# A change to a kernel

A Trainium2 kernel in Tile for eight cores. Each change is traced through the code before it is run; then its result is given, and at the end why.

## The inputs

From the reference program:

~~~python
kernel_name = 'mk_adaln_d1_jaxref_r8_ef8d47'
~~~

The reference program's inputs, by name, type and shape, before any split over the cores:

~~~text
L0_attn_x: bfloat16 [16, 256, 128]
L0_attn_inW_f: bfloat16 [512, 128]
L0_attn_convW_f: bfloat16 [256, 1, 4]
L0_attn_convB_f: bfloat16 [256]
L0_attn_xpW_f: bfloat16 [40, 256]
L0_attn_dtW_f: bfloat16 [256, 8]
L0_attn_dtB_f: bfloat16 [256]
L0_attn_Alog_f: bfloat16 [256, 16]
L0_attn_Dp_f: bfloat16 [256]
L0_attn_outW_f: bfloat16 [128, 256]
L0_attn_inW_b: bfloat16 [512, 128]
L0_attn_convW_b: bfloat16 [256, 1, 4]
L0_attn_convB_b: bfloat16 [256]
L0_attn_xpW_b: bfloat16 [40, 256]
L0_attn_dtW_b: bfloat16 [256, 8]
L0_attn_dtB_b: bfloat16 [256]
L0_attn_Alog_b: bfloat16 [256, 16]
L0_attn_Dp_b: bfloat16 [256]
L0_attn_outW_b: bfloat16 [128, 256]
L0_ffn_router_w: bfloat16 [8, 128]
L0_ffn_w1: bfloat16 [8, 128, 256]
L0_ffn_w2: bfloat16 [8, 256, 128]
L0_c: bfloat16 [16, 128]
L0_wmod: bfloat16 [128, 768]
~~~

## The kernel

This version passes the check below.

~~~python
from concourse import mybir
import concourse.bass as bass
AF = mybir.ActivationFunctionType
ALU = mybir.AluOpType
BF = mybir.dt.bfloat16
F32 = mybir.dt.float32
U32 = mybir.dt.uint32
def input_shard_spec():
    ax = ("core_a", "core_b", "hbm")
    return {"L0_attn_x": (ax, None, None), "L0_c": (ax, None)}
def kernel(tc, ins, outs):
    nc = tc.nc
    I = {k[3:]: v for k, v in ins.items()}
    out = outs[0]
    S = ("f", "b")
    W = lambda name, s: I[f"attn_{name}_{s}"]
    with tc.sbuf_pool(name="const", bufs=1) as cp, \
            tc.sbuf_pool(name="work", bufs=1) as wp, \
            tc.tile_pool(name="scratch", bufs=1, space=bass.MemoryType.DRAM) as dp, \
            tc.tile_pool(name="psum", bufs=2, space=bass.MemoryType.PSUM) as pp:
        def big(name):
            return pp.tile([128, 1024], F32, name=name, tag="big")
        def acc(name):
            return pp.tile([128, 512], F32, name=name, tag="acc")
        def misc(name):
            return pp.tile([128, 512], F32, name=name, tag="misc")
        def k1(shape, dt, name):
            return wp.tile(shape, dt, name=name, tag="k1", bufs=14)
        with tc.manual_schedule():
            body(nc, tc, I, S, W, out, cp, wp, dp, big, acc, misc, k1)
def body(nc, tc, I, S, W, out, cp, wp, dp, big, acc, misc, k1):
    crow = cp.tile([2, 128], BF, name="crow")
    rowsA = cp.tile([4, 128], BF, name="rowsA")
    rowsB = cp.tile([8, 128], BF, name="rowsB")
    x_sb = cp.tile([128, 4, 128], BF, name="x_sb")
    cw = cp.tile([128, 4, 4], BF, name="cw")
    wmod = cp.tile([128, 768], BF, name="wmod")
    al = cp.tile([128, 4, 16], BF, name="al")
    w1 = cp.tile([128, 8, 256], BF, name="w1")
    w2 = cp.tile([128, 16, 128], BF, name="w2")
    rw = cp.tile([8, 128], BF, name="rw")
    inw, xpn, dtn, own = {}, {}, {}, {}
    for s in S:
        inw[s] = k1([128, 4, 128], BF, f"inw_{s}")
        xpn[s] = cp.tile([40, 256], BF, name=f"xpn_{s}")
        dtn[s] = cp.tile([128, 2, 8], BF, name=f"dtn_{s}")
        own[s] = cp.tile([128, 256], BF, name=f"own_{s}")
    def ld_cw(eng, i):
        eng.dma_start(out=cw[:, 2 * i:2 * i + 2, :],
                      in_=W("convW", S[i])[:, :, :].rearrange("(c p) o k -> p c (o k)", p=128))
    def ld_row(eng, t, r, ap):
        eng.dma_start(out=t[r:r + 2, :], in_=ap.rearrange("(c p) -> c p", c=2))
    def ld_inw(s):
        nc.sync.dma_start(out=inw[s][:], in_=W("inW", s)[:, :].rearrange("(c p) d -> p c d", p=128))
    def ld_small(i):
        s = S[i]
        nc.sync.dma_start(out=xpn[s][:], in_=W("xpW", s)[:, :])
        nc.sync.dma_start(out=dtn[s][:], in_=W("dtW", s)[:, :].rearrange("(c p) r -> p c r", p=128))
        nc.sync.dma_start(out=al[:, 2 * i:2 * i + 2, :], in_=W("Alog", s)[:, :].rearrange("(c p) n -> p c n", p=128))
    nc.sync.dma_start(out=x_sb[:].rearrange("p (b j) d -> p b (j d)", b=2),
                      in_=I["attn_x"][:, :, :].rearrange("b (p j) d -> p b (j d)", j=2))
    nc.sync.dma_start(out=crow[:], in_=I["c"][:, :])
    ld_cw(nc.sync, 0)
    ld_inw("f")
    nc.sync.dma_start(out=wmod[:], in_=I["wmod"][:, :])
    ld_small(0)
    ld_inw("b")
    ld_cw(nc.sync, 1)
    ld_small(1)
    for r, (nm, s) in enumerate((("convB", "b"), ("dtB", "b"), ("Dp", "f"), ("Dp", "b"))):
        ld_row(nc.sync, rowsB, 2 * r, W(nm, s)[:])
    for s in S:
        nc.sync.dma_start(out=own[s][:], in_=W("outW", s)[:, :])
    nc.sync.dma_start(out=rw[:], in_=I["ffn_router_w"][:, :])
    ones = cp.tile([128, 128], F32, name="ones")
    nc.vector.memset(ones[:], 1.0)
    ident = cp.tile([128, 128], BF, name="ident")
    identf = cp.tile([128, 128], F32, name="identf")
    for t in (ident, identf):
        nc.gpsimd.affine_select(t[:], ones[:], pattern=[[1, 128]], compare_op=ALU.is_equal,
                                fill=0.0, base=0, channel_multiplier=-1)
    ld_row(nc.gpsimd, rowsA, 0, W("convB", "f")[:])
    ld_row(nc.gpsimd, rowsA, 2, W("dtB", "f")[:])
    warm = cp.tile([128, 512], BF, name="warm")
    nc.vector.memset(warm[:], 0.0)
    hpad = cp.tile([128, 2, 262], BF, name="hpad")
    nc.vector.memset(hpad[:, :, 0:3], 0.0)
    nc.vector.memset(hpad[:, :, 259:262], 0.0)
    nhalf = cp.tile([128, 4], F32, name="nhalf")
    nc.vector.memset(nhalf[:], -0.5)
    ebase = cp.tile([128, 8], F32, name="ebase")
    nc.vector.memset(ebase[:], 2.718281828459045)
    xpT, dtT = {}, {}
    for s in S:
        xpT[s] = cp.tile([128, 2, 48], BF, name=f"xpT_{s}")
        dtT[s] = cp.tile([8, 256], BF, name=f"dtT_{s}")
        nc.vector.memset(xpT[s][:, :, 24:32], 0.0)
    pw = big("ps_warm")
    psm = pw[:, 512:536]
    def warmup(n, w=512):
        for _ in range(n):
            nc.tensor.matmul(pw[:, 0:w], lhsT=warm[:, 0:128], rhs=warm[:, 0:w], start=True, stop=True)
    warmup(5)
    diagc = {0: None, 1: None}
    for i in range(2):
        diagc[i] = wp.tile([128, 2, 4, 128], BF, name=f"diagc{i}", tag="k2", bufs=2)
    def mk_diagc(i, cs):
        for c in cs:
            nc.gpsimd.affine_select(diagc[i][:, c, :, :], cw[:, 2 * i + c, :].unsqueeze(2).to_broadcast([128, 4, 128]),
                                    pattern=[[0, 4], [1, 128]], compare_op=ALU.is_equal,
                                    fill=0.0, base=0, channel_multiplier=-1)
    csil = cp.tile([128, 2], F32, name="csil")
    ps = misc("ps_c")
    nc.tensor.matmul(ps[:, 0:2], lhsT=crow[:], rhs=ident[0:2, 0:2], start=True, stop=True)
    nc.scalar.activation(csil[:], ps[:, 0:2], AF.Silu)
    cwf = cp.tile([128, 4], F32, name="cwf")
    mk_diagc(0, (0,))
    st = wp.tile([128, 4, 6], F32, name="st")
    mv = wp.tile([128, 4, 2], F32, name="mv")
    ve = wp.tile([128, 4], F32, name="ve")
    rstd = wp.tile([128, 4], F32, name="rstd")
    cs3 = cp.tile([128, 3, 2], BF, name="cs3")
    cr = wp.tile([128, 2, 2], F32, name="cr")
    xh = wp.tile([128, 4, 128], BF, name="xh")
    def stat(j):
        nc.vector.bn_stats(st[:, j, :], x_sb[:, j, :])
    def aggr(j):
        nc.vector.bn_aggr(mv[:, j, :], st[:, j, :])
    def rstd_b(b):
        sl = slice(2 * b, 2 * b + 2)
        nc.vector.tensor_scalar_add(ve[:, sl], mv[:, sl, 1], 1e-5)
        nc.gpsimd.tensor_tensor(rstd[:, sl], ve[:, sl], nhalf[:, 0:2], ALU.pow)
    def ln_x(q):
        nc.vector.tensor_scalar(xh[:, q, :], x_sb[:, q, :], mv[:, q, 0:1], rstd[:, q:q + 1], ALU.subtract, ALU.mult)
    stat(0)
    stat(1)
    aggr(0)
    nc.vector.tensor_copy(cwf[:], cw[:, 1, :])
    for k in range(4):
        nc.scalar.activation(diagc[0][:, 1, k, :], ident[:], AF.Copy, scale=cwf[:, k:k + 1])
    aggr(1)
    nc.vector.tensor_copy(cs3[:, 0, :], csil[:])
    rstd_b(0)
    nc.vector.tensor_sub(cr[:, 0, :], csil[:], cs3[:, 0, :])
    stat(2)
    nc.vector.tensor_copy(cs3[:, 1, :], cr[:, 0, :])
    stat(3)
    nc.vector.tensor_sub(cr[:, 1, :], cr[:, 0, :], cs3[:, 1, :])
    aggr(2)
    nc.vector.tensor_copy(cs3[:, 2, :], cr[:, 1, :])
    aggr(3)
    ln_x(0)
    rstd_b(1)
    ln_x(1)
    mk_diagc(1, (0, 1))
    mod = cp.tile([128, 16], F32, name="mod")
    sc1 = cp.tile([128, 4], F32, name="sc1")
    sa = lambda b: mod[:, b:b + 1]
    sb = lambda b: mod[:, 6 + b:7 + b]
    def mod_mm(js, psm=psm):
        for j in js:
            for k in range(3):
                nc.tensor.matmul(psm[:, 2 * j:2 * j + 2], lhsT=wmod[:, 128 * j:128 * j + 128], rhs=cs3[:, k, :],
                                 start=(k == 0), stop=(k == 2))
    cxw = {}
    zwt = cp.tile([128, 2, 256], BF, name="zwt")
    zw = {s: zwt[:, i, :] for i, s in enumerate(S)}
    for s in S:
        cxw[s] = cp.tile([128, 2, 4, 128], BF, name=f"cxw_{s}")
    def prep_conv(i, c, eng):
        s = S[i]
        ps = acc("ps_cx")
        nc.tensor.matmul(ps[:], lhsT=inw[s][:, c, :], rhs=diagc[i][:, c, :, :].rearrange("p k e -> p (k e)"),
                         start=True, stop=True)
        eng(cxw[s][:, c, :, :].rearrange("p k e -> p (k e)"), ps[:])
    def prep_small(i, eng, pool):
        ps = pool("ps_xp")
        small_mm(i, ps)
        small_cp(i, eng, ps)
    def small_mm(i, ps):
        s = S[i]
        for c in range(2):
            nc.tensor.matmul(ps[:, 40 * c:40 * c + 40], lhsT=xpn[s][:, 128 * c:128 * c + 128],
                             rhs=ident[0:40, 0:40], start=True, stop=True)
        for c in range(2):
            nc.tensor.matmul(ps[0:8, 128 + 128 * c:256 + 128 * c], lhsT=dtn[s][:, c, :], rhs=ident[:],
                             start=True, stop=True)
    def small_cp(i, eng, ps):
        s = S[i]
        pv = ps[:, 0:80].rearrange("p (c e) -> p c e", c=2)
        eng(xpT[s][:, :, 0:24], pv[:, :, 0:24])
        eng(xpT[s][:, :, 32:48], pv[:, :, 24:40])
        eng(dtT[s][:], ps[0:8, 128:384])
    def ln_T(b, ps):
        for j in range(2):
            nc.tensor.matmul(ps[:, 128 * j:128 * j + 128], lhsT=xh[:, 2 * b + j, :], rhs=ident[:], start=True, stop=True)
    def ln_h(b, ps):
        nc.vector.tensor_scalar(hpad[:, b, 3:259].rearrange("p (t j) -> p j t", j=2),
                                ps[:, 0:256].rearrange("p (j t) -> p j t", j=2),
                                sc1[:, b:b + 1], sa(b), ALU.mult, ALU.add)
    vecA = mod[:, 12:16]
    vecB = cp.tile([128, 8], F32, name="vecB")
    convB = lambda i, c: vecA[:, c:c + 1] if i == 0 else vecB[:, c:c + 1]
    dtB = lambda i, c: vecA[:, 2 + c:3 + c] if i == 0 else vecB[:, 2 + c:3 + c]
    Dp = lambda i, c: vecB[:, 4 + 2 * i + c:5 + 2 * i + c]
    warmup(2)
    prep_conv(0, 0, nc.scalar.copy)
    warmup(1, 128)
    mod_mm((0, 1))
    ps0 = misc("ps_xT")
    ln_T(0, ps0)
    nc.vector.tensor_scalar_add(sc1[:, 0:2], psm[:, 2:4], 1.0)
    nc.vector.tensor_copy(mod[:, 0:4], psm[:, 0:4])
    ln_h(0, ps0)
    prep_conv(0, 1, nc.scalar.copy)
    mod_mm((2, 3, 4, 5))
    nc.tensor.matmul(psm[:, 12:16], lhsT=rowsA[:], rhs=ident[0:4, 0:4], start=True, stop=True)
    nc.scalar.copy(mod[:, 4:16], psm[:, 4:16])
    ln_x(2)
    ln_x(3)
    u, sz, delta, duT, dtt, dB, cbc, ct, Bt = {}, {}, {}, {}, {}, {}, {}, {}, {}
    for s in S:
        for c in range(2):
            u[s, c] = cp.tile([128, 512], BF, name=f"u_{s}{c}")
            delta[s, c] = cp.tile([128, 512], F32, name=f"delta_{s}{c}")
            sz[s, c] = cp.tile([128, 512], BF, name=f"sz_{s}{c}")
        dtt[s] = cp.tile([8, 512], BF, name=f"dtt_{s}")
        ct[s] = cp.tile([48, 512], BF, name=f"ct_{s}")
        Bt[s] = cp.tile([128, 4, 16], BF, name=f"Bt_{s}")
    def bsl(bs):
        return slice(256 * bs[0], 256 * bs[-1] + 256)
    def u_mm(i, c, bs, ps):
        s = S[i]
        for n, b in enumerate(bs):
            for k in range(4):
                o = k if s == "f" else 6 - k
                nc.tensor.matmul(ps[:, 256 * n:256 * n + 256], lhsT=cxw[s][:, c, k, :], rhs=hpad[:, b, o:o + 256],
                                 start=(k == 0), stop=(k == 3))
    def u_silu(i, c, bs, ps):
        nc.scalar.activation(u[S[i], c][:, bsl(bs)], ps[:, 0:256 * len(bs)], AF.Silu, bias=convB(i, c))
    def z_mm(s, c, ps):
        nc.tensor.matmul(ps[:], lhsT=zw[s][:, 128 * c:128 * c + 128], rhs=hpad[:, :, 3:259], start=True, stop=True)
    def z_silu(s, c, ps):
        nc.scalar.activation(sz[s, c][:], ps[:], AF.Silu)
    def dc_mm(s, bs, ps):
        for c in range(2):
            nc.tensor.matmul(ps[0:48, 0:256 * len(bs)], lhsT=xpT[s][:, c, :], rhs=u[s, c][:, bsl(bs)],
                             start=(c == 0), stop=(c == 1))
    def dtt_cp(s, bs, ps, eng):
        eng(dtt[s][:, bsl(bs)], ps[0:8, 0:256 * len(bs)])
    def ct_cp(s, bs, ps, eng=nc.vector.tensor_copy):
        eng(ct[s][32:48, bsl(bs)], ps[32:48, 0:256 * len(bs)])
    def c_bcast(s, b, split):
        cd = dp.tile([16, 256], BF, name=f"cd_{s}{b}")
        nc.sync.dma_start(out=cd[:], in_=ct[s][32:48, 256 * b:256 * b + 256])
        cbc[s, b] = cp.tile([128, 16, 256], BF, name=f"cbc_{s}{b}", tag="cbc", bufs=3)
        n = 16 // split
        for g in range(split):
            nc.sync.dma_start(out=cbc[s, b][:, n * g:n * g + n, :],
                              in_=cd[n * g:n * g + n, :].unsqueeze(0).to_broadcast([128, n, 256]))
    def B_mm(s, bs, ps):
        for b in bs:
            for k in range(2):
                q = 2 * b + k
                for c in range(2):
                    nc.tensor.matmul(ps[:, 16 * q:16 * q + 16], lhsT=u[s, c][:, 128 * q:128 * q + 128],
                                     rhs=xpT[s][:, c, 8:24], start=(c == 0), stop=(c == 1))
    def B_cp(s, bs, ps):
        q = slice(2 * bs[0], 2 * bs[-1] + 2)
        nc.vector.tensor_copy(Bt[s][:, q, :].rearrange("p a n -> p (a n)"), ps[:, 16 * q.start:16 * q.stop])
    def B_diag(s, b, split):
        for k in range(2):
            dB[s, 2 * b + k] = cp.tile([128, 16, 128], BF, name=f"dB_{s}{2 * b + k}", tag="dB", bufs=6)
        n = 16 // split
        for g in range(split):
            for k in range(2):
                nc.gpsimd.affine_select(dB[s, 2 * b + k][:, n * g:n * g + n, :],
                                        Bt[s][:, 2 * b + k, n * g:n * g + n].unsqueeze(2).to_broadcast([128, n, 128]),
                                        pattern=[[0, n], [1, 128]], compare_op=ALU.is_equal,
                                        fill=0.0, base=0, channel_multiplier=-1)
    def dt_mm(s, c, bs, ps):
        nc.tensor.matmul(ps[:, 0:256 * len(bs)], lhsT=dtT[s][:, 128 * c:128 * c + 128], rhs=dtt[s][:, bsl(bs)],
                         start=True, stop=True)
    def sp_act(i, c, bs, ps):
        nc.scalar.activation(delta[S[i], c][:, bsl(bs)], ps[:, 0:256 * len(bs)], AF.Softplus, bias=dtB(i, c))
    def du_mul(s, b, cs=(0, 1), r=None):
        r = [] if r is None else r
        for c in cs:
            d = wp.tile([128, 256], BF, name=f"du{c}", tag=f"du{c}", bufs=2)
            nc.vector.tensor_mul(d[:], delta[s, c][:, 256 * b:256 * b + 256], u[s, c][:, 256 * b:256 * b + 256])
            r.append(d)
        return r
    def du_Tc(s, b, c, du, eng, ps):
        duT[s, b, c] = cp.tile([128, 2, 128], BF, name=f"duT_{s}{b}{c}")
        for k in range(2):
            nc.tensor.matmul(ps[:, 128 * k:128 * k + 128], lhsT=du[:, 128 * k:128 * k + 128], rhs=ident[:],
                             start=True, stop=True)
        eng(duT[s, b, c][:].rearrange("p a d -> p (a d)"), ps[:, 0:256])
    def du_T(s, b, du, eng, ps):
        t = cp.tile([128, 2, 2, 128], BF, name=f"duT_{s}{b}")
        for c in range(2):
            for k in range(2):
                nc.tensor.matmul(ps[:, 256 * c + 128 * k:256 * c + 128 * k + 128],
                                 lhsT=du[c][:, 128 * k:128 * k + 128], rhs=ident[:], start=True, stop=True)
            duT[s, b, c] = t[:, c, :, :]
        eng(t[:].rearrange("p c a d -> p (c a d)"), ps[:])
    A = cp.tile([128, 4, 16], F32, name="A")
    ea = wp.tile([128, 4, 16], F32, name="ea")
    A0 = cp.tile([128, 8], F32, name="A0")
    def mk_A0():
        e0 = wp.tile([128, 8], F32, name="e0")
        nc.gpsimd.tensor_tensor(e0[:], ebase[:], al[:, 0, 0:8], ALU.pow)
        nc.gpsimd.tensor_scalar(A0[:], e0[:], -1.0, None, ALU.mult)
    def mk_A():
        nc.scalar.activation(ea[:], al[:], AF.Exp)
        nc.scalar.activation(A[:], ea[:], AF.Copy, scale=-1.0)
    vcopy = nc.vector.tensor_copy
    hg = cp.tile([128, 2, 2], F32, name="hg")
    gt = wp.tile([128, 4, 2, 2], F32, name="gt")
    g_ = mod[:, 0:12].rearrange("p (h s) -> p h s", h=2)[:, :, 4:6]
    for c in range(2):
        ps = acc("ps_u")
        u_mm(0, c, (0,), ps)
        u_silu(0, c, (0,), ps)
        if c == 0:
            ps1 = misc("ps_xT")
            ln_T(1, ps1)
            nc.vector.tensor_scalar(gt[:, 0, :, :], g_, 0.0, 2.0, ALU.is_ge, ALU.mult)
            nc.vector.tensor_scalar_add(sc1[:, 2:4], mod[:, 8:10], 1.0)
            ln_h(1, ps1)
    psf = misc("ps_xp")
    small_mm(0, psf)
    nc.vector.tensor_copy(xpT["f"][:, :, 0:24], psf[:, 0:80].rearrange("p (c e) -> p c e", c=2)[:, :, 0:24])
    nc.vector.tensor_copy(xpT["f"][:, :, 32:48], psf[:, 0:80].rearrange("p (c e) -> p c e", c=2)[:, :, 24:40])
    vcopy(dtT["f"][:], psf[0:8, 128:384])
    nc.vector.tensor_scalar_add(gt[:, 1, :, :], gt[:, 0, :, :], -1.0)
    mk_A0()
    psu = [acc("ps_u1"), acc("ps_u1")]
    for c in range(2):
        u_mm(0, c, (1,), psu[c])
    psb = misc("ps_B")
    B_mm("f", (0,), psb)
    B_cp("f", (0,), psb)
    nc.vector.tensor_mul(gt[:, 2, :, :], g_, gt[:, 1, :, :])
    B_diag("f", 0, 4)
    for c in range(2):
        u_silu(0, c, (1,), psu[c])
    psd0 = misc("ps_dc")
    dc_mm("f", (0,), psd0)
    dtt_cp("f", (0,), psd0, vcopy)
    nc.vector.scalar_tensor_tensor(gt[:, 3, :, :], gt[:, 2, :, :], 0.25, gt[:, 1, :, :], ALU.max, ALU.mult)
    psc = [acc("ps_cxb"), acc("ps_cxb")]
    def cxb_mm(c):
        nc.tensor.matmul(psc[c][:], lhsT=inw["b"][:, c, :], rhs=diagc[1][:, c, :, :].rearrange("p k e -> p (k e)"),
                         start=True, stop=True)
    def cxb_cp(c):
        vcopy(cxw["b"][:, c, :, :].rearrange("p k e -> p (k e)"), psc[c][:])
    cxb_mm(0)
    psd1 = misc("ps_dc")
    dc_mm("f", (1,), psd1)
    dtt_cp("f", (1,), psd1, vcopy)
    ct_cp("f", (0,), psd0)
    c_bcast("f", 0, 4)
    nc.vector.tensor_scalar_mul(hg[:], gt[:, 3, :, :], 0.5)
    cxb_mm(1)
    cxb_cp(0)
    pst = [big("ps_dt"), misc("ps_dt")]
    for c in range(2):
        dt_mm("f", c, (0, 1), pst[c])
        sp_act(0, c, (0, 1), pst[c])
    psb = misc("ps_B")
    B_mm("f", (1,), psb)
    ct_cp("f", (1,), psd1)
    du0 = du_mul("f", 0, (0,))
    B_cp("f", (1,), psb)
    du_Tc("f", 0, 0, du0[0], vcopy, acc("ps_duT"))
    cxb_cp(1)
    c_bcast("f", 1, 1)
    nc.sync.dma_start(out=w1[:], in_=I["ffn_w1"][:, :, :].rearrange("e d f -> d e f"))
    nc.sync.dma_start(out=w2[:], in_=I["ffn_w2"][:, :, :].rearrange("e (c p) d -> p (e c) d", p=128))
    du1 = du_mul("f", 1, (0,))
    groups = [(i, c, g) for i in range(2) for c in range(2) for g in range(4)]
    SEQ = [(0, 0), (1, 0), (0, 1), (2, 0), (1, 1), (3, 0), (2, 1), (4, 0), (3, 1), (5, 0), (6, 0), (4, 1), (7, 0)]
    SEQ += [(q, 0) for q in range(8, 16)] + [(q, 1) for q in (5, 6, 7)] + [(q, 1) for q in range(8, 16)]
    ON_DVE = {1, 10, 20, 31}
    NOW = {20, 31}
    dA, pbs, hs, hcs, yps, yg = {}, {}, {}, {}, {}, {}
    dgD = cp.tile([128, 4, 128], BF, name="dgD")
    halves = []
    def exps(q, bs, ks=range(4)):
        i, c, g = groups[q]
        s = S[i]
        if (q, bs[0]) not in dA:
            if len(bs) == 2:
                t = wp.tile([128, 2, 4, 256], F32, name="dA", tag="dA", bufs=6)
            else:
                if not halves:
                    p = wp.tile([128, 2, 4, 256], F32, name="dA", tag="dA", bufs=6)
                    halves.extend([p[:, 0:1, :, :], p[:, 1:2, :, :]])
                t = halves.pop(0)
            rc = 0 if s == "f" else 255
            nc.vector.memset(t[:, :, :, rc:rc + 1], 0.0)
            for n, b in enumerate(bs):
                dA[q, b] = t[:, n, :, :]
            dA["t", q, bs[0]] = t
        t = dA["t", q, bs[0]]
        lo = 1 if s == "f" else 0
        src = delta[s, c][:].rearrange("p (b t) -> p b t", b=2)
        for k in ks:
            nc.scalar.activation(t[:, :, k, lo:lo + 255], src[:, bs[0]:bs[-1] + 1, lo:lo + 255], AF.Exp,
                                 scale=A0[:, 4 * g + k:4 * g + k + 1] if q < 2 else
                                 A[:, 2 * i + c, 4 * g + k:4 * g + k + 1])
    def dbu(k):
        q, b = SEQ[k]
        i, c, g = groups[q]
        s = S[i]
        pb = big("ps_dbu")
        pbs[k] = pb
        pv = pb[:].rearrange("p (n t) -> p n t", n=4)
        for h in range(2):
            for k_ in range(2):
                nc.tensor.matmul(pv[:, 2 * h:2 * h + 2, 128 * k_:128 * k_ + 128],
                                 lhsT=duT[s, b, c][:, k_, :],
                                 rhs=dB[s, 2 * b + k_][:, 4 * g + 2 * h:4 * g + 2 * h + 2, :], start=True, stop=True)
    def scan(k):
        q, b = SEQ[k]
        s = S[groups[q][0]]
        pb = pbs[k]
        h_ = wp.tile([128, 1024], BF, name="h_", tag="h_", bufs=3)
        hs[k] = h_
        a_ = dA[q, b].rearrange("p n t -> p (n t)")
        nsp = 4 if k in (0, 13) else 1
        for m in range(nsp):
            sl = slice(1024 // nsp * m, 1024 // nsp * (m + 1))
            if s == "f":
                nc.vector.tensor_tensor_scan(h_[:, sl], a_[:, sl], pb[:, sl], 0.0, ALU.mult, ALU.add)
            else:
                nc.vector.tensor_tensor_scan(h_[:, sl][:, ::-1], a_[:, sl][:, ::-1], pb[:, sl][:, ::-1], 0.0,
                                             ALU.mult, ALU.add)
    def hc(k):
        q, b = SEQ[k]
        i, c, g = groups[q]
        hcs[k] = wp.tile([128, 1024], BF, name="hc", tag="hc", bufs=4)
        eng = nc.vector if k in ON_DVE else nc.gpsimd
        cv = cbc[S[i], b][:, 4 * g:4 * g + 4, :].rearrange("p n t -> p (n t)")
        for sl in ((slice(0, 512), slice(512, 1024)) if k == 31 else (slice(0, 1024),)):
            eng.tensor_mul(hcs[k][:, sl], hs[k][:, sl], cv[:, sl])
    def ysum(k):
        q, b = SEQ[k]
        i, c, g = groups[q]
        if g == 0:
            yps[b] = acc("ps_y")
            nc.tensor.matmul(yps[b][:, 0:256], lhsT=dgD[:, 2 * i + c, :], rhs=u[S[i], c][:, 256 * b:256 * b + 256],
                             start=True, stop=False)
        nc.tensor.matmul(yps[b][:, 0:256], lhsT=ident[:], rhs=warm[:, 0:256], start=False, stop=False)
        for m in range(4):
            nc.tensor.matmul(yps[b][:, 0:256], lhsT=ident[:], rhs=hcs[k][:, 256 * m:256 * m + 256],
                             start=False, stop=(g == 3 and m == 3))
    def ygate(k):
        q, b = SEQ[k]
        i, c, g = groups[q]
        if g == 3:
            yg[b, i, c] = wp.tile([128, 256], BF, name=f"yg{b}{i}{c}")
            nc.vector.tensor_mul(yg[b, i, c][:], yps[b][:, 0:256], sz[S[i], c][:, 256 * b:256 * b + 256])
    exps(0, (0,))
    dbu(0)
    psz = acc("ps_zw")
    for i, s in enumerate(S):
        for c in range(2):
            nc.tensor.matmul(psz[:, 256 * i + 128 * c:256 * i + 128 * c + 128], lhsT=inw[s][:, 2 + c, :], rhs=ident[:],
                             start=True, stop=True)
    psw = misc("ps_w")
    small_mm(1, psw)
    nc.tensor.matmul(psw[:, 400:408], lhsT=rowsB[:], rhs=ident[0:8, 0:8], start=True, stop=True)
    nc.scalar.copy(zwt[:].rearrange("p s e -> p (s e)"), psz[:])
    small_cp(1, nc.scalar.copy, psw)
    nc.scalar.copy(vecB[:], psw[:, 400:408])
    exps(1, (0,))
    du_Tc("f", 1, 0, du1[0], nc.scalar.copy, misc("ps_duT"))
    B_diag("f", 1, 2)
    exps(0, (1,))
    mk_A()
    exps(2, (0, 1))
    dga = cp.tile([128, 2, 128], BF, name="dga")
    owT = cp.tile([128, 2, 2, 2, 128], BF, name="owT")
    gbb = cp.tile([128, 3, 128], F32, name="gbb")
    rhg = cp.tile([128, 1], F32, name="rhg")
    rT = cp.tile([128, 8], F32, name="rT")
    iota8 = cp.tile([128, 8], F32, name="iota8")
    def bg_gates():
        nc.gpsimd.affine_select(dga[:], hg[:, 0, :].unsqueeze(2).to_broadcast([128, 2, 128]),
                                pattern=[[0, 2], [1, 128]], compare_op=ALU.is_equal,
                                fill=0.0, base=0, channel_multiplier=-1)
        nc.gpsimd.iota(iota8[:], pattern=[[1, 8]], base=0, channel_multiplier=0, allow_small_or_imprecise_dtypes=True)
    def bg_ow(i):
        ps = misc("ps_ow")
        for c in range(2):
            nc.tensor.matmul(ps[:, 256 * c:256 * c + 256], lhsT=own[S[i]][:, 128 * c:128 * c + 128],
                             rhs=dga[:].rearrange("p b o -> p (b o)"), start=True, stop=True)
        nc.scalar.copy(owT[:, :, i, :, :].rearrange("p b c o -> p c b o"),
                       ps[:].rearrange("p (c b o) -> p c b o", c=2, b=2))
    def bg_dg():
        keep["dg"] = wp.tile([128, 3, 128], F32, name="dg")
        nc.vector.reciprocal(rhg[:], hg[:, 1, 1:2])
        for b in range(3):
            nc.scalar.activation(keep["dg"][:, b, :], identf[:], AF.Copy, scale=hg[:, 1, b:b + 1] if b < 2 else rhg[:])
    def bg_gb():
        dg = keep["dg"]
        ps = misc("ps_gb")
        nc.tensor.matmul(ps[:, 0:384], lhsT=ones[:], rhs=dg[:].rearrange("p b o -> p (b o)"), start=True, stop=True)
        nc.tensor.matmul(ps[:, 384:392], lhsT=rw[:], rhs=ident[0:8, 0:8], start=True, stop=True)
        nc.scalar.copy(gbb[:].rearrange("p b o -> p (b o)"), ps[:, 0:384])
        nc.scalar.copy(rT[:], ps[:, 384:392])
    T = {0: {}, 1: {}}
    units = [(i, c) for i in range(2) for c in range(2)]
    def t_o(b, units, ps):
        for j in range(2):
            if units[0] == (0, 0):
                nc.tensor.matmul(ps[j][:, 0:128], lhsT=ident[:], rhs=x_sb[:, 2 * b + j, :], start=True, stop=False)
            for i, c in units:
                nc.tensor.matmul(ps[j][:, 0:128], lhsT=yg[b, i, c][:].rearrange("p (t j) -> p j t", j=2)[:, j, :],
                                 rhs=owT[:, b, i, c, :], start=False, stop=((i, c) == (1, 1)))
    def t_x1(b, ps):
        t = T[b]
        st2 = wp.tile([128, 2, 6], F32, name=f"st2_{b}")
        mv2 = wp.tile([128, 2, 2], F32, name=f"mv2_{b}")
        ve2 = wp.tile([128, 2], F32, name=f"ve2_{b}")
        rs2 = wp.tile([128, 2], F32, name=f"rs2_{b}")
        for j in range(2):
            nc.vector.bn_stats(st2[:, j, :], ps[j][:, 0:128])
        for j in range(2):
            nc.vector.bn_aggr(mv2[:, j, :], st2[:, j, :])
        nc.vector.tensor_scalar_add(ve2[:], mv2[:, :, 1], 1e-5)
        nc.gpsimd.tensor_tensor(rs2[:], ve2[:], nhalf[:, 0:2], ALU.pow)
        t["mv2"], t["rs2"], t["pso"] = mv2, rs2, ps
        if b == 0:
            x1 = t["x1"] = k1([128, 2, 128], F32, f"x1_{b}")
            for j in range(2):
                nc.scalar.copy(x1[:, j, :], ps[j][:, 0:128])
            t_xh2(b)
        else:
            t["x1c"] = k1([128, 2, 128], F32, "x1c")
            for j in range(2):
                nc.vector.tensor_scalar(t["x1c"][:, j, :], ps[j][:, 0:128], mv2[:, j, 0:1], None, ALU.subtract)
            t["x1g"] = k1([128, 2, 128], F32, "x1g")
            nc.vector.tensor_mul(t["x1g"][:], t["psot"][:].rearrange("p (j n) -> p j n", j=2)[:, :, 0:128],
                                 gbb[:, 2, :].unsqueeze(1).to_broadcast([128, 2, 128]))
    def t_xh2(b):
        t = T[b]
        xh2 = t["xh2"] = k1([128, 2, 128], F32, f"xh2_{b}")
        for j in range(2):
            nc.gpsimd.tensor_scalar(xh2[:, j, :], t["x1"][:, j, :], t["mv2"][:, j, 0:1], t["rs2"][:, j:j + 1],
                                    ALU.subtract, ALU.mult)
    def t_h2(b):
        t = T[b]
        ps = [misc("ps_hT"), misc("ps_hT")]
        h2f = t["h2f"] = k1([128, 256], F32, f"h2f_{b}")
        h2 = t["h2"] = wp.tile([128, 256], BF, name=f"h2_{b}")
        def h2a(o, j):
            nc.scalar.activation(o[:, 128 * j:128 * j + 128], ps[j][:, 0:128], AF.Identity,
                                 scale=sc1[:, 2 + b:3 + b], bias=sb(b))
        def h2v(o, p):
            nc.vector.tensor_scalar(o, p, sc1[:, 2 + b:3 + b], sb(b), ALU.mult, ALU.add)
        if b == 0:
            for j in range(2):
                nc.tensor.transpose(ps[j][:, 0:128], t["xh2"][:, j, :], identf[:])
            for o in (h2, h2f):
                for j in range(2):
                    h2a(o, j)
        else:
            xhb = k1([128, 2, 128], BF, "xhb")
            xh2 = k1([128, 2, 128], F32, "xh2_1")
            nc.vector.tensor_scalar(xhb[:, 0, :], t["x1c"][:, 0, :], t["rs2"][:, 0:1], None, ALU.mult)
            nc.scalar.activation(xhb[:, 1, :], t["x1c"][:, 1, :], AF.Copy, scale=t["rs2"][:, 1:2])
            for j in range(2):
                nc.tensor.matmul(ps[j][:, 0:128], lhsT=xhb[:, j, :], rhs=ident[:], start=True, stop=True)
                nc.vector.tensor_scalar(xh2[:, j, :], t["x1c"][:, j, :], t["rs2"][:, j:j + 1], None, ALU.mult)
            h2v(h2[:, 0:128], ps[0][:, 0:128])
            h2a(h2, 1)
            for j in range(2):
                nc.tensor.transpose(t["bt"][:, 128 * j:128 * j + 128], xh2[:, j, :], identf[:])
            t_res(1)
            h2v(h2f[:], t["bt"][:, 0:256])
        t["gl"] = {}
        t["oe"] = wp.tile([128, 4, 2, 2, 128], BF, name=f"oe_{b}", tag="oe", bufs=1)
    def t_router(b):
        t = T[b]
        ps = misc("ps_r") if b == 0 else t["bt"][:, 512:1024]
        for j in range(2):
            nc.tensor.matmul(ps[:, 8 * j:8 * j + 8], lhsT=t["h2f"][:, 128 * j:128 * j + 128], rhs=rT[:],
                             start=True, stop=True)
        lg = t["lg"] = wp.tile([128, 2, 8], F32, name=f"lg_{b}")
        (nc.scalar.copy if b == 0 else vcopy)(lg[:].rearrange("p j e -> p (j e)"), ps[:, 0:16])
    def t_e1_mm(b, e, ps):
        for c in range(2):
            nc.tensor.matmul(ps[:, 256 * c:256 * c + 256], lhsT=w1[:, e, 128 * c:128 * c + 128], rhs=T[b]["h2"][:],
                             start=True, stop=True)
    def t_gelu(b, e, ps):
        gl = T[b]["gl"][e] = k1([128, 2, 256], BF, "gl")
        nc.scalar.activation(gl[:].rearrange("p c t -> p (c t)"), ps[:, 0:512], AF.Gelu)
    def t_e1(b, e):
        ps = misc("ps_e1")
        t_e1_mm(b, e, ps)
        t_gelu(b, e, ps)
    def t_e1p(e):
        t = big("ps_e1")
        for i in range(2):
            t_e1_mm(1, e + i, t[:, 512 * i:512 * i + 512])
        return [t[:, 0:512], t[:, 512:1024]]
    def t_tanh(b, th, dd):
        nc.scalar.activation(th[:], dd[:], AF.Tanh, scale=0.5)
    def t_top(b, fill=lambda: None):
        t = T[b]
        lg = t["lg"]
        mx = wp.tile([128, 2, 8], F32, name=f"mx_{b}")
        ix = wp.tile([128, 2, 8], U32, name=f"ix_{b}")
        ixf = t["ixf"] = wp.tile([128, 2, 2], F32, name=f"ixf_{b}")
        dd = wp.tile([128, 2], F32, name=f"dd_{b}")
        th = t["th"] = wp.tile([128, 2], F32, name=f"th_{b}")
        for j in range(2):
            nc.vector.max(mx[:, j, :], lg[:, j, :])
        fill()
        nc.vector.tensor_sub(dd[:], mx[:, :, 0], mx[:, :, 1])
        if b == 0:
            t_tanh(b, th, dd)
        t["dd"] = dd
        for j in range(2):
            nc.vector.max_index(ix[:, j, :], mx[:, j, :], lg[:, j, :])
        nc.vector.tensor_copy(ixf[:], ix[:, :, 0:2])
        oh = wp.tile([128, 2, 2, 8], F32, name=f"oh_{b}")
        nc.vector.tensor_tensor(oh[:], iota8[:].unsqueeze(1).unsqueeze(1).to_broadcast([128, 2, 2, 8]),
                                ixf[:].unsqueeze(3).to_broadcast([128, 2, 2, 8]), ALU.is_equal)
        sd = t["sd"] = wp.tile([128, 2, 2, 8], F32, name=f"sd_{b}")
        nc.vector.tensor_add(sd[:, 0, :, :], oh[:, :, 0, :], oh[:, :, 1, :])
        nc.vector.tensor_sub(sd[:, 1, :, :], oh[:, :, 0, :], oh[:, :, 1, :])
    def t_we(b):
        t = T[b]
        we = t["we"] = wp.tile([128, 2, 8], F32, name=f"we_{b}")
        for j in range(2):
            nc.vector.scalar_tensor_tensor(we[:, j, :], t["sd"][:, 1, j, :], t["th"][:, j:j + 1], t["sd"][:, 0, j, :],
                                           ALU.mult, ALU.add)
    def t_e2(b, p, es=(0, 1)):
        t = T[b]
        ps = misc("ps_e2")
        for j in range(2):
            for e in es:
                o = 256 * j + 128 * e
                for c in range(2):
                    nc.tensor.matmul(ps[:, o:o + 128], lhsT=t["gl"][2 * p + e][:, c, 128 * j:128 * j + 128],
                                     rhs=w2[:, 2 * (2 * p + e) + c, :], start=(c == 0), stop=(c == 1))
        if b == 0 or (p, es) == (3, (1,)):
            for j in range(2):
                for e in es:
                    nc.scalar.activation(t["oe"][:, p, j, e, :], ps[:, 256 * j + 128 * e:256 * j + 128 * e + 128],
                                         AF.Copy, scale=t["we"][:, j, 2 * p + e:2 * p + e + 1])
        else:
            sl, n = slice(es[0], es[-1] + 1), len(es)
            nc.vector.tensor_mul(t["oe"][:, p, :, sl, :],
                                 ps[:, 0:512].rearrange("p (j e d) -> p j e d", j=2, e=2)[:, :, sl, :],
                                 t["we"][:, :, 2 * p + es[0]:2 * p + es[-1] + 1].unsqueeze(3).to_broadcast([128, 2, n, 128]))
    def t_res(b):
        t = T[b]
        t["ps_f"] = acc("ps_f")
        nc.tensor.matmul(t["ps_f"][:, 0:256], lhsT=identf[:], rhs=t["x1g"][:].rearrange("p j d -> p (j d)"),
                         start=True, stop=False)
    def t_sum(b, p, es=(0, 1)):
        t = T[b]
        if p == 0 and b == 0:
            t["ps_f"] = acc("ps_f")
        for e in es:
            nc.tensor.matmul(t["ps_f"][:, 0:256], lhsT=ident[:], rhs=t["oe"][:, p, :, e, :],
                             start=(b == 0 and p == 0 and e == 0), stop=(p == 3 and e == 1))
    def tail_warm():
        bt = T[1]["bt"] = big("ps_bt")
        for _ in range(4):
            nc.tensor.matmul(bt[:, 512:1024], lhsT=warm[:, 0:128], rhs=warm[:], start=True, stop=True)
    def t_ft(b):
        t = T[b]
        t["ft"] = k1([128, 2, 128], F32, f"ft_{b}")
        nc.vector.tensor_mul(t["ft"][:], t["ps_f"][:, 0:256].rearrange("p (j d) -> p j d", j=2),
                             gbb[:, b, :].unsqueeze(1).to_broadcast([128, 2, 128]))
    def t_mine(b):
        t = T[b]
        mine = t["mine"] = wp.tile([128, 256], BF, name=f"mine_{b}")
        psv = t["ps_f"][:, 0:256].rearrange("p (j d) -> p j d", j=2)
        gv = gbb[:, b, :].unsqueeze(1).to_broadcast([128, 2, 128])
        if b == 1:
            nc.vector.tensor_mul(mine[:].rearrange("p (j d) -> p j d", j=2), psv, gv)
            return
        nc.vector.tensor_add(mine[:], t["ft"][:].rearrange("p j d -> p (j d)"), t["x1"][:].rearrange("p j d -> p (j d)"))
    def t_out(b, parts):
        mine = T[b]["mine"]
        every = wp.tile([128, 8, 256], BF, name=f"every{b}")
        n = 128 // parts
        sl = [slice(n * g, n * g + n) for g in range(parts)]
        with tc.collective(replica_groups=[list(range(8))], shared_outs=[every[:]], sems=parts) as cc:
            for g in range(parts):
                cc.remote_dma_broadcast_einops(every[sl[g]], mine[sl[g]], remote_sem=cc.sems[g],
                                               repeat="R p f -> S p R f")
            for g in range(parts):
                cc.wait_inc(cc.sems[g], 16, acquire=[every[sl[g]]])
        for g in range(parts):
            (nc.sync, nc.scalar)[g % 2].dma_start(out=out[:, :, :].rearrange("(r b) (p j) d -> b p r (j d)", b=2, j=2)[b, sl[g]],
                              in_=every[sl[g]])
    keep = {}
    tailE = [(q, (0,)) for q in range(9, 16)] + [(q, (1,)) for q in (5, 6, 7)] + [(q, (1,)) for q in range(8, 16)]
    def nextE():
        exps(*tailE.pop(0))
    def slot_pe(k):
        if k == 0:
            du_mul("f", 0, (1,), keep.setdefault("duc1", []))
            du_mul("f", 1, (1,), keep["duc1"])
            nc.gpsimd.affine_select(dgD[:], vecB[:, 4:8].unsqueeze(2).to_broadcast([128, 4, 128]),
                                    pattern=[[0, 4], [1, 128]], compare_op=ALU.is_equal,
                                    fill=0.0, base=0, channel_multiplier=-1)
            exps(1, (1,))
            bg_gates()
        elif k == 1:
            ps = misc("ps_duT")
            t = cp.tile([128, 2, 2, 128], BF, name="duT_fc1")
            for b in range(2):
                for k_ in range(2):
                    nc.tensor.matmul(ps[:, 256 * b + 128 * k_:256 * b + 128 * k_ + 128],
                                     lhsT=keep["duc1"][b][:, 128 * k_:128 * k_ + 128], rhs=ident[:], start=True, stop=True)
                duT["f", b, 1] = t[:, b, :, :]
            nc.scalar.copy(t[:].rearrange("p b a d -> p (b a d)"), ps[:])
            exps(3, (0, 1))
        elif k == 2:
            exps(4, (0, 1))
        elif k == 3:
            pass
        elif k == 4:
            exps(5, (0,))
            keep["u0"] = misc("ps_u")
            u_mm(1, 0, (0, 1), keep["u0"])
        elif k == 5:
            keep["u1"] = misc("ps_u")
            u_mm(1, 1, (0, 1), keep["u1"])
        elif k == 7:
            for c in range(2):
                u_silu(1, c, (0, 1), keep[f"u{c}"])
            for s in S:
                for c in range(2):
                    ps = misc("ps_z")
                    z_mm(s, c, ps)
                    z_silu(s, c, ps)
            exps(6, (0,))
        elif k == 8:
            keep["dc"] = misc("ps_dc")
            dc_mm("b", (0, 1), keep["dc"])
            dtt_cp("b", (0, 1), keep["dc"], nc.scalar.copy)
            keep["B"] = misc("ps_B")
            B_mm("b", (0, 1), keep["B"])
        elif k == 9:
            B_cp("b", (0, 1), keep["B"])
            ct_cp("b", (0, 1), keep["dc"], nc.scalar.copy)
            c_bcast("b", 0, 1)
            exps(7, (0,))
            B_diag("b", 0, 1)
            for c in range(2):
                ps = misc("ps_dt")
                dt_mm("b", c, (0, 1), ps)
                sp_act(1, c, (0, 1), ps)
        elif k == 11:
            keep["du"] = du_mul("b", 0)
            exps(8, (0,), range(0, 2))
        elif k == 12:
            bg_dg()
            nextE(), nextE(), nextE(), nextE()
        elif k == 14:
            keep["du"] = du_mul("b", 1)
        elif k == 15:
            du_T("b", 1, keep["du"], nc.scalar.copy, misc("ps_duT"))
            c_bcast("b", 1, 1)
        elif k == 20:
            B_diag("b", 1, 1)
        elif k == 16:
            bg_ow(0)
        elif k == 17:
            bg_ow(1)
        elif k == 18:
            bg_gb()
        elif k == 22:
            nextE()
            pso = [misc("ps_o"), misc("ps_o")]
            t_o(0, units, pso)
            t_x1(0, pso)
        elif k == 24:
            t_h2(0)
        elif k == 25:
            t_router(0)
        elif k == 26:
            t_top(0)
            t_e1(0, 0)
            t_e1(0, 1)
        elif k == 27:
            t_we(0)
            for e in (2, 3, 4):
                t_e1(0, e)
        elif k == 28:
            for e in (5, 6, 7):
                t_e1(0, e)
        elif k == 29:
            t_e2(0, 0)
            t_e2(0, 1)
        elif k == 30:
            t_e2(0, 2)
            t_e2(0, 3)
        if k == 23:
            nextE()
        if 13 <= k and tailE and k not in (22, 26):
            nextE()
    last = len(SEQ) - 1
    for k in range(len(SEQ)):
        if k < last and k != 12:
            dbu(k + 1)
        if k >= 2 and k - 2 not in NOW:
            ysum(k - 2)
        if k - 1 in NOW:
            ysum(k - 1)
        if k == 12:
            du_T("b", 0, keep["du"], nc.scalar.copy, misc("ps_duT"))
            exps(8, (0,), range(2, 4))
            dbu(13)
        scan(k)
        if k in NOW or k not in ON_DVE:
            hc(k)
        if k >= 1 and k - 1 in ON_DVE and k - 1 not in NOW:
            hc(k - 1)
        if k == 7:
            slot_pe(k)
        for m in (k - 2, k - 1):
            if m >= 0 and ((m in NOW) == (m == k - 1)):
                ygate(m)
        if k != 7:
            slot_pe(k)
    psot = T[1]["psot"] = big("ps_o")
    pso = [psot[:, 0:512], psot[:, 512:1024]]
    t_o(1, units[:3], pso)
    ysum(last - 1)
    ysum(last)
    ygate(last)
    t_o(1, units[3:], pso)
    t_x1(1, pso)
    for p in range(4):
        t_sum(0, p)
    tail_warm()
    t_h2(1)
    t_e1(1, 0)
    t_e1(1, 1)
    t_router(1)
    t_ft(0)
    t_top(1, lambda: t_mine(0))
    pe = t_e1p(2)
    t_gelu(1, 2, pe[0])
    t_gelu(1, 3, pe[1])
    t_tanh(1, T[1]["th"], T[1]["dd"])
    t_we(1)
    pe = t_e1p(4)
    t_gelu(1, 4, pe[0])
    t_gelu(1, 5, pe[1])
    t_e2(1, 0)
    pe = t_e1p(6)
    t_gelu(1, 6, pe[0])
    t_gelu(1, 7, pe[1])
    t_e2(1, 1)
    t_sum(1, 0)
    t_e2(1, 2)
    t_sum(1, 1)
    t_e2(1, 3, (0,))
    t_e2(1, 3, (1,))
    t_sum(1, 2)
    t_sum(1, 3)
    t_out(0, 1)
    t_mine(1)
    t_out(1, 4)
~~~

## The check

Each version is built for the chip and then run in the instruction-level simulator with its race detector on. The run must end, and the outputs must be finite and agree with the reference within bounds. A version can fail by a data race, a semaphore race, a deadlock, NaN or inf, wrong values, a read of memory that it has not written, or a refusal by the build. The simulator fills memory that was never written with NaN and refuses most reads of bytes that still belong to an earlier tile. Tile gives a tile its slot at its first write; tiles of one tag take their slots in the order in which the code first writes them, while other ready work may be reordered; a deadlock over slots is found when the kernel is built.

## Change 1, to the kernel above

~~~diff
--- before.py
+++ after.py
@@ -86,8 +86,6 @@
     hpad = cp.tile([128, 2, 262], BF, name="hpad")
     nc.vector.memset(hpad[:, :, 0:3], 0.0)
     nc.vector.memset(hpad[:, :, 259:262], 0.0)
-    nhalf = cp.tile([128, 4], F32, name="nhalf")
-    nc.vector.memset(nhalf[:], -0.5)
     ebase = cp.tile([128, 8], F32, name="ebase")
     nc.vector.memset(ebase[:], 2.718281828459045)
     xpT, dtT = {}, {}
@@ -117,7 +115,6 @@
     mk_diagc(0, (0,))
     st = wp.tile([128, 4, 6], F32, name="st")
     mv = wp.tile([128, 4, 2], F32, name="mv")
-    ve = wp.tile([128, 4], F32, name="ve")
     rstd = wp.tile([128, 4], F32, name="rstd")
     cs3 = cp.tile([128, 3, 2], BF, name="cs3")
     cr = wp.tile([128, 2, 2], F32, name="cr")
@@ -128,8 +125,7 @@
         nc.vector.bn_aggr(mv[:, j, :], st[:, j, :])
     def rstd_b(b):
         sl = slice(2 * b, 2 * b + 2)
-        nc.vector.tensor_scalar_add(ve[:, sl], mv[:, sl, 1], 1e-5)
-        nc.gpsimd.tensor_tensor(rstd[:, sl], ve[:, sl], nhalf[:, 0:2], ALU.pow)
+        nc.gpsimd.tensor_scalar(rstd[:, sl], mv[:, sl, 1], 1e-5, -0.5, ALU.add, ALU.pow)
     def ln_x(q):
         nc.vector.tensor_scalar(xh[:, q, :], x_sb[:, q, :], mv[:, q, 0:1], rstd[:, q:q + 1], ALU.subtract, ALU.mult)
     stat(0)
@@ -382,6 +378,7 @@
     groups = [(i, c, g) for i in range(2) for c in range(2) for g in range(4)]
     SEQ = [(0, 0), (1, 0), (0, 1), (2, 0), (1, 1), (3, 0), (2, 1), (4, 0), (3, 1), (5, 0), (6, 0), (4, 1), (7, 0)]
     SEQ += [(q, 0) for q in range(8, 16)] + [(q, 1) for q in (5, 6, 7)] + [(q, 1) for q in range(8, 16)]
+    last = len(SEQ) - 1
     ON_DVE = {1, 10, 20, 31}
     NOW = {20, 31}
     dA, pbs, hs, hcs, yps, yg = {}, {}, {}, {}, {}, {}
@@ -452,7 +449,8 @@
             yps[b] = acc("ps_y")
             nc.tensor.matmul(yps[b][:, 0:256], lhsT=dgD[:, 2 * i + c, :], rhs=u[S[i], c][:, 256 * b:256 * b + 256],
                              start=True, stop=False)
-        nc.tensor.matmul(yps[b][:, 0:256], lhsT=ident[:], rhs=warm[:, 0:256], start=False, stop=False)
+        if k < last - 1:
+            nc.tensor.matmul(yps[b][:, 0:256], lhsT=ident[:], rhs=warm[:, 0:256], start=False, stop=False)
         for m in range(4):
             nc.tensor.matmul(yps[b][:, 0:256], lhsT=ident[:], rhs=hcs[k][:, 256 * m:256 * m + 256],
                              start=False, stop=(g == 3 and m == 3))
@@ -486,7 +484,7 @@
     gbb = cp.tile([128, 3, 128], F32, name="gbb")
     rhg = cp.tile([128, 1], F32, name="rhg")
     rT = cp.tile([128, 8], F32, name="rT")
-    iota8 = cp.tile([128, 8], F32, name="iota8")
+    iota8 = cp.tile([128, 8], U32, name="iota8")
     def bg_gates():
         nc.gpsimd.affine_select(dga[:], hg[:, 0, :].unsqueeze(2).to_broadcast([128, 2, 128]),
                                 pattern=[[0, 2], [1, 128]], compare_op=ALU.is_equal,
@@ -524,14 +522,12 @@
         t = T[b]
         st2 = wp.tile([128, 2, 6], F32, name=f"st2_{b}")
         mv2 = wp.tile([128, 2, 2], F32, name=f"mv2_{b}")
-        ve2 = wp.tile([128, 2], F32, name=f"ve2_{b}")
         rs2 = wp.tile([128, 2], F32, name=f"rs2_{b}")
         for j in range(2):
             nc.vector.bn_stats(st2[:, j, :], ps[j][:, 0:128])
         for j in range(2):
             nc.vector.bn_aggr(mv2[:, j, :], st2[:, j, :])
-        nc.vector.tensor_scalar_add(ve2[:], mv2[:, :, 1], 1e-5)
-        nc.gpsimd.tensor_tensor(rs2[:], ve2[:], nhalf[:, 0:2], ALU.pow)
+        nc.gpsimd.tensor_scalar(rs2[:], mv2[:, :, 1], 1e-5, -0.5, ALU.add, ALU.pow)
         t["mv2"], t["rs2"], t["pso"] = mv2, rs2, ps
         if b == 0:
             x1 = t["x1"] = k1([128, 2, 128], F32, f"x1_{b}")
@@ -579,7 +575,6 @@
             h2a(h2, 1)
             for j in range(2):
                 nc.tensor.transpose(t["bt"][:, 128 * j:128 * j + 128], xh2[:, j, :], identf[:])
-            t_res(1)
             h2v(h2f[:], t["bt"][:, 0:256])
         t["gl"] = {}
         t["oe"] = wp.tile([128, 4, 2, 2, 128], BF, name=f"oe_{b}", tag="oe", bufs=1)
@@ -614,7 +609,6 @@
         lg = t["lg"]
         mx = wp.tile([128, 2, 8], F32, name=f"mx_{b}")
         ix = wp.tile([128, 2, 8], U32, name=f"ix_{b}")
-        ixf = t["ixf"] = wp.tile([128, 2, 2], F32, name=f"ixf_{b}")
         dd = wp.tile([128, 2], F32, name=f"dd_{b}")
         th = t["th"] = wp.tile([128, 2], F32, name=f"th_{b}")
         for j in range(2):
@@ -626,10 +620,9 @@
         t["dd"] = dd
         for j in range(2):
             nc.vector.max_index(ix[:, j, :], mx[:, j, :], lg[:, j, :])
-        nc.vector.tensor_copy(ixf[:], ix[:, :, 0:2])
         oh = wp.tile([128, 2, 2, 8], F32, name=f"oh_{b}")
         nc.vector.tensor_tensor(oh[:], iota8[:].unsqueeze(1).unsqueeze(1).to_broadcast([128, 2, 2, 8]),
-                                ixf[:].unsqueeze(3).to_broadcast([128, 2, 2, 8]), ALU.is_equal)
+                                ix[:, :, 0:2].unsqueeze(3).to_broadcast([128, 2, 2, 8]), ALU.is_equal)
         sd = t["sd"] = wp.tile([128, 2, 2, 8], F32, name=f"sd_{b}")
         nc.vector.tensor_add(sd[:, 0, :, :], oh[:, :, 0, :], oh[:, :, 1, :])
         nc.vector.tensor_sub(sd[:, 1, :, :], oh[:, :, 0, :], oh[:, :, 1, :])
@@ -641,14 +634,14 @@
                                            ALU.mult, ALU.add)
     def t_e2(b, p, es=(0, 1)):
         t = T[b]
-        ps = misc("ps_e2")
+        ps = big("ps_e2") if b == 1 and (p == 2 or es == (1,)) else misc("ps_e2")
         for j in range(2):
             for e in es:
                 o = 256 * j + 128 * e
                 for c in range(2):
                     nc.tensor.matmul(ps[:, o:o + 128], lhsT=t["gl"][2 * p + e][:, c, 128 * j:128 * j + 128],
                                      rhs=w2[:, 2 * (2 * p + e) + c, :], start=(c == 0), stop=(c == 1))
-        if b == 0 or (p, es) == (3, (1,)):
+        if b == 0:
             for j in range(2):
                 for e in es:
                     nc.scalar.activation(t["oe"][:, p, j, e, :], ps[:, 256 * j + 128 * e:256 * j + 128 * e + 128],
@@ -848,17 +841,19 @@
     t_h2(1)
     t_e1(1, 0)
     t_e1(1, 1)
+    t_ft(0)
+    t_mine(0)
     t_router(1)
-    t_ft(0)
-    t_top(1, lambda: t_mine(0))
+    t_top(1)
     pe = t_e1p(2)
     t_gelu(1, 2, pe[0])
-    t_gelu(1, 3, pe[1])
     t_tanh(1, T[1]["th"], T[1]["dd"])
     t_we(1)
+    t_gelu(1, 3, pe[1])
     pe = t_e1p(4)
     t_gelu(1, 4, pe[0])
     t_gelu(1, 5, pe[1])
+    t_res(1)
     t_e2(1, 0)
     pe = t_e1p(6)
     t_gelu(1, 6, pe[0])
@@ -866,8 +861,8 @@
     t_e2(1, 1)
     t_sum(1, 0)
     t_e2(1, 2)
+    t_e2(1, 3, (0,))
     t_sum(1, 1)
-    t_e2(1, 3, (0,))
     t_e2(1, 3, (1,))
     t_sum(1, 2)
     t_sum(1, 3)
~~~

### Trace

1. The hunks, in the order of the diff.
 - `nhalf`, its memset and `ve` go. `rstd_b` becomes one gpsimd `tensor_scalar` with add then pow, reading `mv[:, sl, 1]`.
 - `last` is also assigned next to `SEQ`. `ysum` issues its zero matmul only for `k < last - 1`.
 - `iota8` turns from F32 to U32.
 - `t_x1` drops `ve2` and does add and pow in one gpsimd op on `mv2`.
 - `t_res(1)` leaves `t_h2` and moves to just before `t_e2(1, 0)`. It touches tag `acc` and the k1 tile `x1g`.
 - `t_top` drops `ixf` and compares `iota8` with `ix` directly.
 - `t_e2` draws from `big` for b 1 with p 2 or es (1,). The last half pair moves from ScalarE to VectorE.
 - In the tail, `t_ft(0)`, `t_mine(0)`, `t_gelu(1, 3)` and one `t_e2` change place.

2. Does anything still name `nhalf`, `ve` or `ve2`? The only uses of `nhalf[:, 0:2]` were the two pow lines, and both are replaced. `ve` and `ve2` were read only there.

3. Is the new gpsimd op legal and fed? `mv` and `mv2` are F32 SBUF tiles from `wp`, so the rule that GpSimd cannot reach PSUM is not touched. `mv[:, sl, 1]` is [128, 2] with a step of 2, matching `rstd[:, sl]`. The kernel already runs pow on gpsimd through `tensor_tensor`, and a two-op gpsimd `tensor_scalar` with subtract and mult in `t_xh2`. The Trainium skill does not list which ALU pairs GpSimd accepts, so a small doubt stays. The result is (var + 1e-5)^-0.5 as before. For b 0 the bytes come from `aggr(0)` and `aggr(1)`, both before `rstd_b(0)`; for b 1 from `aggr(2)` and `aggr(3)`, both before `rstd_b(1)`. The access is tracked across engines by Tile.

4. Is `last` bound when `ysum` runs? `len(SEQ)` is 13 + 8 + 3 + 8 = 32, so `last` is 31, and the later assignment gives the same value. The omitted zero matmul concerns k 30 and 31, which are q 14 and 15, that is g 2 and 3. Neither opens a group: `start=True` is under `g == 0`. The omitted term multiplies `warm`, which is zero. The stop still falls on g 3, m 3. The sum is unchanged.

5. Does the U32 comparison give the same one-hot? `max_index` writes `ix` as U32, all 8 per j, and `ix[:, :, 0:2]` is read. `iota8` holds 0 to 7. The VectorE page of the Trainium skill says integer operands are converted to fp32 and are exact below 2^24. Both inputs have one dtype, and `oh` stays F32 with 0 or 1. `iota8` has no other reader, and `bg_gates` writes it in slot 0.

6. Can the moved `t_res(1)` lose `x1g` to another k1 tile? The k1 first writes are `inw_f`, `inw_b`, `x1_0`, `xh2_0`, `h2f_0`, eight `gl` of b 0 (13 so far), `x1c` 14, `x1g` 15, `xhb` 16, `xh2_1` 17, `h2f_1` 18, `gl` 0 and 1 as 19 and 20, `ft_0` 21, and `gl` 2 to 7 as 22 to 27. A strict rotation would hand `x1g`'s slot to tile 29, which does not exist.

7. The same count raises a question about `x1_0`: tile 17 minus 14 is tile 3, while `t_mine(0)` reads `x1_0` after `xh2_1` is written, in both versions. A strict rotation would make that a cycle in the passing code, so the constant has to be resolved. Slots come from a free pool, and at tile 17 the two `inw` tiles, `xh2_0`, `h2f_0` and the eight b 0 `gl` tiles have all had their last reader issued. Live then are `x1_0`, `x1c`, `x1g`, `xhb` and `xh2_1`, five of 14. The change moves `t_mine(0)` earlier, so `x1_0` is freed sooner. At `gl` 5 live tiles are `x1g` and `gl` 0 to 5, seven in all. No wait on a later reader arises.

8. Is the accumulation of `ps_f` for b 1 still opened first? `t_res(1)` carries `start=True` and `stop=False` and sits before `t_e2(1, 0)`; the first `t_sum(1, 0)` is later and has `start` False because b is 1. The page on PSUM says the `first_mm` matmul clears the bits of its whole bank, so a second opener in that bank would matter. `acc` tiles are whole banks, and no other `acc` is drawn after it. With two `acc` slots, the order is the last `ps_y`, `ps_f` of b 0, `ps_f` of b 1. The third takes the slot of `ps_y`, whose last reader is `ygate(last)`, before `t_x1(1, pso)`. `t["ps_f"]` is bound before the sums use it.

9. Does the extra load on `big` make a cycle? There are two slots of two banks. The order in the tail is `psot`, `bt`, pair 2/3, pair 4/5, pair 6/7, `e2` p 2, `e2` p 3 half. Pair 2/3 replaces `psot`, last read by the `x1g` multiply. Pair 4/5 replaces `bt`, last read by the `lg` copy in `t_router(1)`. Pair 6/7 replaces pair 2/3, after `t_gelu(1, 3)`, which was moved but stays ahead of `t_e1p(4)`. `e2` p 2 replaces pair 4/5 after gelu 4 and 5. The last replaces pair 6/7 after gelu 6 and 7. Each needed reader is earlier in the text, so no engine's queue waits on its own later work.

10. Are shapes right for `big` in `t_e2`? o runs over 0, 128, 256, 384, all within the first bank. The read is `ps[:, 0:512]`. For es (1,), writes land at 128:256 and 384:512, and `sl` is `slice(1, 2)`, so exactly those are read; nothing unwritten is touched. The weight slice is 7:8, broadcast to [128, 2, 1, 128]. The multiply has one PSUM input and one SBUF input, within the limit of one PSUM tensor input for VectorE.

11. Do the remaining moves keep producers ahead? `t_ft(0)` reads `ps_f` of b 0 after all `t_sum(0, p)`, and `gbb` from slot 18. `t_mine(0)` follows `t_ft(0)` and precedes `t_out(0, 1)`. `t_top(1)` uses the default `fill`. `t_tanh` and `t_we` come before any `t_e2(1, ...)`. `t_e2(1, 3, (0,))` now precedes `t_sum(1, 1)`; it writes `oe` at p 3, disjoint from p 1. `oe` has one slot, and `oe_1` is first written after every `t_sum(0, p)`. misc in the tail is two `ps_hT`, two `ps_e1`, e2 p 0, p 1, and p 3 half: each waits on earlier readers only.

12. Weighing: no fault followed to a failure. The riskiest new access is `e2` p 2 in `big`, closed by `t_gelu(1, 5, pe[1])` standing before it. The remaining doubt is acceptance of add then pow by gpsimd `tensor_scalar` and of the U32 operands. The forecast is that the version passes.

Verdict before the run: it passes the check (chance of passing: 88 in 100).

### Result

The version was refused by the build.

~~~text
AssertionError: tensor_scalar on nc.gpsimd: op0=add and op1=pow must each be one of bypass, add, subtract, mult, max, min, is_equal, is_gt, is_ge, is_le, is_lt, the Pool engine's TENSOR_SCALAR op set (neuron-cc: NCC_IXCG966 "Instruction engine check failed (Pool)"; a bit-vector op pair is a Vector-engine-only form there, NCC_IBIR766). not_equal and the bit-vector ops run on nc.vector.tensor_scalar; divide, pow, mod and abs_max on neither engine's tensor_scalar
~~~

## Trying a fix

Step 3 raised this doubt and step 12 kept it. The message refuses `op0=add and op1=pow` on `nc.gpsimd`; pow is outside its set. `rstd_b` and `t_x1` both need GpSimd's legal scalar add, then the already used `tensor_tensor` pow with `nhalf`; `ve` and `ve2` can stay removed.

~~~diff
--- before.py
+++ after.py
@@ -87,4 +87,6 @@
     nc.vector.memset(hpad[:, :, 0:3], 0.0)
     nc.vector.memset(hpad[:, :, 259:262], 0.0)
+    nhalf = cp.tile([128, 4], F32, name="nhalf")
+    nc.vector.memset(nhalf[:], -0.5)
     ebase = cp.tile([128, 8], F32, name="ebase")
     nc.vector.memset(ebase[:], 2.718281828459045)
@@ -126,5 +128,6 @@
     def rstd_b(b):
         sl = slice(2 * b, 2 * b + 2)
-        nc.gpsimd.tensor_scalar(rstd[:, sl], mv[:, sl, 1], 1e-5, -0.5, ALU.add, ALU.pow)
+        nc.gpsimd.tensor_scalar(rstd[:, sl], mv[:, sl, 1], 1e-5, None, ALU.add)
+        nc.gpsimd.tensor_tensor(rstd[:, sl], rstd[:, sl], nhalf[:, 0:2], ALU.pow)
     def ln_x(q):
         nc.vector.tensor_scalar(xh[:, q, :], x_sb[:, q, :], mv[:, q, 0:1], rstd[:, q:q + 1], ALU.subtract, ALU.mult)
@@ -528,5 +531,6 @@
         for j in range(2):
             nc.vector.bn_aggr(mv2[:, j, :], st2[:, j, :])
-        nc.gpsimd.tensor_scalar(rs2[:], mv2[:, :, 1], 1e-5, -0.5, ALU.add, ALU.pow)
+        nc.gpsimd.tensor_scalar(rs2[:], mv2[:, :, 1], 1e-5, None, ALU.add)
+        nc.gpsimd.tensor_tensor(rs2[:], rs2[:], nhalf[:, 0:2], ALU.pow)
         t["mv2"], t["rs2"], t["pso"] = mv2, rs2, ps
         if b == 0:
~~~

Both refused pairs become a lone add and the pow form that the passing kernel already builds. The pow now runs in place: each output element depends only on its own input, on the same partitions, and Tile orders the two ops. `nhalf` restores 16 bytes per partition, which the passing kernel also held. A hidden refusal of the U32 iota or comparison remains the main risk; slot orders in the tail show no cycle. Chance of passing: 86 in 100.

The patched version passed the check.

The run confirms that the patched version builds and passes; it was not run on a chip. The patch cures the fault for the check: both instructions of the refused form are gone. It gives up the single-instruction form and brings back `nhalf`. Correction to the text before the patch: "both need GpSimd's legal scalar add" is too strong, since the passing kernel adds with `nc.vector.tensor_scalar_add`. No other hunk was tested alone.

## Why change 1 failed

The deciding rule goes by instruction form as well as by ALU op, and it comes from the build's message: `pow` is taken by neither engine's `tensor_scalar`. Before the change, the power in `rstd_b` and `t_x1` was a `tensor_tensor` against `nhalf`, and the epsilon add was an instruction of its own. The `tensor_tensor` form of the power protected both lines.

On a chip. The build refuses this version, so no program exists and nothing reaches a chip.

The trace in hindsight. Step 3 went wrong. It reached both new instructions and asked whether they were legal, then leaned on two neighbours: `pow` on gpsimd through `tensor_tensor`, and a gpsimd `tensor_scalar` with subtract and mult in `t_xh2`. Neither is `tensor_scalar` with `pow`. It left only "a small doubt", which step 12 carried into a forecast of a pass.

The code held a hint. Every power in the passing kernel is a gpsimd `tensor_tensor` with a constant tile as one operand: `nhalf` as the exponent in `rstd_b` and `t_x1`, `ebase` as the base in `mk_A0`. In `mk_A0` the very next line is a gpsimd `tensor_scalar`, doing only `ALU.mult`. Keeping an exponent in a tile with its own memset suggests that the immediate form was not available; it does not prove it.

The other doubt of step 12, over the U32 operands, did not come true: the patched version keeps them and passes.

To carry over. When a change moves an ALU op from `tensor_tensor` with a constant tile to an immediate of `tensor_scalar`, check that op against the set allowed for that instruction on that engine. The same op in another instruction form on the engine does not settle it.
